# A change to a kernel

A Trainium2 kernel in raw Bass. Each change is traced through the code before it is run; then its result is given, and at the end why.

## The inputs

The reference program's inputs, by name, type and shape:

~~~text
x: float32 [2, 1024, 256]
ctx_1024: float32 [2, 77, 256]
L0_attn_Wq: float32 [256, 256]
L0_attn_bq: float32 [256]
L0_attn_Wk: float32 [256, 256]
L0_attn_bk: float32 [256]
L0_attn_Wv: float32 [256, 256]
L0_attn_bv: float32 [256]
L0_attn_q_scale: float32 [16]
L0_attn_q_bias: float32 [16]
L0_attn_k_scale: float32 [16]
L0_attn_k_bias: float32 [16]
L0_attn_v_scale: float32 [16]
L0_attn_v_bias: float32 [16]
L0_attn_Wo: float32 [256, 256]
L0_attn_bo: float32 [256]
L0_xattn_Wq: float32 [256, 256]
L0_xattn_bq: float32 [256]
L0_xattn_Wk: float32 [256, 256]
L0_xattn_bk: float32 [256]
L0_xattn_Wv: float32 [256, 256]
L0_xattn_bv: float32 [256]
L0_xattn_Wo: float32 [256, 256]
L0_xattn_bo: float32 [256]
L0_ffn_router_w: float32 [8, 256]
L0_ffn_router_b: float32 [8]
L0_ffn_expert_w: float32 [8, 256, 256]
L0_ffn_expert_b: float32 [8, 256]
L1_attn_qkv_w: float32 [256, 768]
L1_attn_qkv_b: float32 [768]
L1_attn_out_w: float32 [256, 256]
L1_attn_out_b: float32 [256]
L1_xattn_Wq: float32 [256, 256]
L1_xattn_bq: float32 [256]
L1_xattn_Wk: float32 [256, 256]
L1_xattn_bk: float32 [256]
L1_xattn_Wv: float32 [256, 256]
L1_xattn_bv: float32 [256]
L1_xattn_gamma: float32 [256]
L1_xattn_beta: float32 [256]
L1_ffn_Wr: float32 [256, 8]
L1_ffn_br: float32 [8]
L1_ffn_W1: float32 [8, 256, 1024]
L1_ffn_b1: float32 [8, 1024]
L1_ffn_W2: float32 [8, 1024, 256]
L1_ffn_b2: float32 [8, 256]
~~~

## The kernel

This version passes the check below. Parts that the changes do not touch are left out, as marked.

~~~python
from contextlib import ExitStack
import concourse.bass as bass
from concourse import mybir
F32 = mybir.dt.float32
BF16 = mybir.dt.bfloat16
I32 = mybir.dt.int32
U32 = mybir.dt.uint32
ALU = mybir.AluOpType
ACT = mybir.ActivationFunctionType
AX = mybir.AxisListType
P = 128
B, S, D = 2, 1024, 256
KD = D // P
NH, HD = 16, 16
T = B * S // P
TB = T // B
C = 77
E, F = 8, 1024
KF = F // P
BANK = 512
G = 4
NG = NH // G
NU = B * NG
# ... lines 24 to 27 left out
NSLOT = len(QUERY_PARTS)
KS = NSLOT * HD
KM = KS + 2
NST = 3
PR = 8
SCALE = HD ** -0.5
# ... lines 34 to 36 left out
NTB = 4
# ... lines 38 to 40 left out
class Region:
    def __init__(self, arena, size):
        self.arena, self.size, self.at = arena, size, 0
    def f32(self, n):
        a = self.at
        self.at += n
        assert self.at <= self.size, (self.at, self.size)
# ... lines 48 to 50 left out
def fills(causal):
    out = []
    for i in range(TB):
        keys = (i + 1) * P if causal else S
        for k in range(0, keys, BANK):
            out.append((i, k // BANK, min(BANK, keys - k)))
    return out
def build(nc, a, out):
    ctx = ExitStack()
    with ctx:
        sems = {}
        KEPT = ("const", "w_in", "xw_in", "kblk", "xv", "xs_clear", "x_in", "out", "e0_x")
        def sem(name):
            if name not in sems:
                sems[name] = nc.alloc_semaphore(name)
            return sems[name]
        SIZE = 53200
        arena = ctx.enter_context(nc.sbuf_tensor("arena", [P, SIZE], F32))
        PS = ctx.enter_context(nc.psum_tensor("banks", [P, 8, BANK], F32))
# ... lines 70 to 72 left out
        parts_dram = [scratch(f"parts{l}", [2, NPART, B * D, S], BF16) for l in range(2)]
        v_dram = [scratch(f"v{l}", [NU, P, TB, G * SLOT]) for l in range(2)]
# ... lines 75 to 79 left out
        hT = R.f32(KD * B * S).rearrange("p (k n) -> p k n", k=KD)
        ident = R.f32(P)
        identb = R.bf16(P)
# ... lines 83 to 85 left out
        future = R.bf16(P)
        futureT = R.bf16(P)
# ... lines 88 to 91 left out
        count = R.f32(32)
        order = R.f32(E)
        hmask = R.f32(8)
        base_mark = R.at
# ... lines 96 to 112 left out
        work_mark = R.at
        W0_IN, XW_IN, W_IN = 16 * 12, 16 * (8 + 2 * 5), 16 * 13
        CONST = 17
        def prepare(block):
            R.at = work_mark
# ... lines 118 to 129 left out
            def _(sp):
# ... lines 131 to 136 left out
                for i, n in enumerate(("Wq", "Wk", "Wv")):
                    load(w_qkv[0][:, 0:KD, i * D:(i + 1) * D], a[f"L0_attn_{n}"].rearrange("(k p) n -> p k n", p=P), "w0_in")
                for i, n in enumerate(("bq", "bk", "bv")):
                    load(w_qkv[0][:, 2, i * D:(i + 1) * D], a[f"L0_attn_{n}"].partition_broadcast(P), "w0_in")
                for i, n in enumerate("qkv"):
# ... lines 142 to 169 left out
            def _(pool):
# ... lines 171 to 178 left out
                pool.iota(count, pattern=[[1, 32]], base=0, channel_multiplier=0,
# ... lines 180 to 189 left out
                pool.affine_select(out=future, in_=tmp, compare_op=ALU.is_ge, fill=MASKED, base=0,
                                   pattern=[[-1, P]], channel_multiplier=1).then_inc(sem("const"), 1)
                pool.affine_select(out=futureT, in_=tmp, compare_op=ALU.is_ge, fill=MASKED, base=0,
# ... lines 193 to 196 left out
                pool.tensor_copy(identb, ident).then_inc(sem("const"), 1)
            @block.vector
            def _(dve):
                dve.wait_ge(sem("w0_in"), W0_IN)
                flat = w_qkv[0].rearrange("p k (h d) -> p (k h) d", d=HD)
                dve.tensor_reduce(cmean, flat, AX.X, ALU.add).then_inc(sem("centre"), 1)
# ... lines 203 to 208 left out
            def _(pe):
# ... lines 210 to 227 left out
                for l in range(2):
                    for half in range(KD):
                        if n >= 2:
                            pe.wait_ge(sem("kt"), n - 1)
# ... lines 232 to 247 left out
            def _(dve):
# ... lines 249 to 261 left out
                for l in range(2):
                    for half in range(KD):
# ... lines 264 to 266 left out
                        dve.tensor_scalar(kt_raw[:, 0, :], PS[:, 3 + n % 2, 0:B * C], xk_b[l][:, half:half + 1], None,
                                          ALU.add).then_inc(sem("kt"), 1)
                        dve.wait_ge(sem("kt"), n + 1)
# ... lines 270 to 364 left out
        def qkv0(block):
            s = "q0"
            R.at = work_mark
            parts = [R.bf16(NPART * 4 * S).rearrange("p (n c t) -> p n c t", n=NPART, c=4) for _ in range(B)]
# ... lines 369 to 371 left out
            ub = [R.f32(BANK) for _ in range(3)]
# ... lines 373 to 380 left out
            def _(pe):
                pe.wait_ge(sem("centre"), 3)
                for i in range(T + 4):
                    if i < T:
# ... lines 385 to 388 left out
                        for n0, nw in ((0, BANK), (BANK, 3 * D - BANK)):
                            for k in range(KD):
                                mm = pe.matmul(PS[:, b0 + n0 // BANK, 0:nw], hT[:, k, i * P:(i + 1) * P],
                                               w_qkv[0][:, k, n0:n0 + nw], start=(k == 0), stop=(k == KD - 1))
                        mm.then_inc(sem(s + "_ps"), 1)
                    if i >= 4:
                        t = i - 4
                        pe.wait_ge(sem(s + "_n"), t + 1)
# ... lines 397 to 402 left out
            def _(dve):
                dve.wait_ge(sem("centre"), 3)
                for i in range(T + 2):
# ... lines 406 to 413 left out
                    if 1 <= i <= T:
                        t = i - 1
                        dve.wait_ge(sem(s + "_sq"), t + 1)
                        dve.tensor_reduce(ss[t % 4], sq[t % 2].rearrange("p (h d) -> p h d", d=HD), AX.X,
# ... lines 418 to 434 left out
            def _(pool):
                for v in vt:
                    pool.memset(v[:, :, HD:SLOT], 1.0).then_inc(sem(s + "_vpad"), 1)
                def norm(t):
# ... lines 439 to 446 left out
                    pool.tensor_tensor(c3[:, 0:2], c3[:, 0:2], ln_bias[:, 0:2].unsqueeze(2).to_broadcast([P, 2, NH, HD]),
                                       ALU.add).then_inc(sem(s + "_n"), 1)
# ... lines 449 to 474 left out
        def qkv1(block):
            s = "q1"
            R.at = work_mark
            parts = [R.bf16(NPART * 4 * S).rearrange("p (n c t) -> p n c t", n=NPART, c=4) for _ in range(B)]
            u_bufs = [R.f32(BANK) for _ in range(3)]
            vt = [R.f32(NH * SLOT).rearrange("p (h s) -> p h s", h=NH) for _ in range(2)]
            def where(i):
                b, m, half = i // 8, (i % 8) // 2, i % 2
                return b, m, half
            def source(i):
                b, m, half = where(i)
                return PS[:, 4 + i % 2, :], b_qk1[:, m:m + 1], s + "_ps", i + 1
            def dest(i, n):
                b, m, half = where(i)
                return parts[b][:, n, m, half * BANK:(half + 1) * BANK]
            act_split, pool_split = split_chunks(s, parts, u_bufs, source, dest)
            @block.tensor
            def _(pe):
                pe.wait_ge(sem("w_in"), W_IN)
                pe.wait_ge(sem("ln3_hT"), T)
                for i in range(16):
                    b, m, half = where(i)
                    if i >= 2:
                        pe.wait_ge(sem(s + "_s1"), i - 1)
                    for k in range(KD):
                        mm = pe.matmul(PS[:, 4 + i % 2, :], w_qkv[1][:, k, m * P:(m + 1) * P],
                                       hT[:, k, b * S + half * BANK:b * S + (half + 1) * BANK],
                                       start=(k == 0), stop=(k == KD - 1))
                    mm.then_inc(sem(s + "_ps"), 1)
                    if i >= 2:
                        pe.wait_ge(sem(s + "_v"), i - 1)
                    for k in range(KD):
                        mm = pe.matmul(PS[:, i % 2, 0:D], hT[:, k, i * P:(i + 1) * P], w_qkv[1][:, k, 2 * D:3 * D],
                                       start=(k == 0), stop=(k == KD - 1))
                    mm.then_inc(sem(s + "_vps"), 1)
            @block.scalar
            def _(act):
                act.wait_ge(sem("w_in"), W_IN)
                for i in range(17):
                    act_split(act, i)
            @block.gpsimd
            def _(pool):
                pool.wait_ge(sem("e0_x"), T)
                for v in vt:
                    pool.memset(v[:, :, HD:SLOT], 1.0).then_inc(sem(s + "_vpad"), 1)
                for i in range(17):
                    pool_split(pool, i)
            @block.vector
            def _(dve):
                dve.wait_ge(sem("w_in"), W_IN)
                for t in range(T):
                    dve.wait_ge(sem(s + "_vps"), t + 1)
                    if t >= 2:
                        dve.wait_ge(sem(f"{s}_vst{t % 2}"), 16 * (t // 2))
                    else:
                        dve.wait_ge(sem(s + "_vpad"), 2)
                    dve.tensor_tensor(vt[t % 2][:, :, 0:HD], PS[:, t % 2, 0:D].rearrange("p (h d) -> p h d", d=HD),
                                      w_qkv[1][:, 2, 2 * D:3 * D].rearrange("p (h d) -> p h d", d=HD),
                                      ALU.add).then_inc(sem(s + "_v"), 1)
            @block.sync
            def _(sp):
                for t in range(T):
                    sp.wait_ge(sem(s + "_v"), t + 1)
                    b = t // TB
                    sp.dma_start(v_dram[1][b * NG:(b + 1) * NG, :, t % TB, :].rearrange("g p n -> p g n"),
                                 vt[t % 2].rearrange("p (g j) s -> p g (j s)", g=NG)).then_inc(sem(f"{s}_vst{t % 2}"), 16)
                for b in range(B):
                    store_parts(sp, s, 1, b, parts)
        def attention(block, l, causal):
            s, q = f"a{l}", f"q{l}"
            R.at = work_mark
            qst = [R.bf16(G * S).rearrange("p (j t) -> p j t", j=G) for _ in range(NST)]
            kst = [R.bf16(G * S).rearrange("p (j t) -> p j t", j=G) for _ in range(NST)]
            spare = hT.rearrange("p k n -> p (k n)")
            VW = TB * G * SLOT
            vst = [spare[:, r * VW:(r + 1) * VW].rearrange("p (t j s) -> p t j s", t=TB, j=G) for r in range(NST)]
            prob = [R.f32(S) for _ in range(PR)]
            osb = spare[:, NST * VW:NST * VW + S]
            m2 = R.f32(G * TB * 2).rearrange("p (j t a) -> p j t a", j=G, a=2)
            mx = R.f32(G * TB).rearrange("p (j t) -> p j t", j=G)
            mh = R.bf16(2 * G * TB)
            mhl = mh.rearrange("p (c j t) -> p c j t", c=2, j=G)
            mT = R.bf16(P)
            rs = R.f32(TB * G).rearrange("p (t j) -> p t j", t=TB)
# ... lines 559 to 573 stand in the diff
            def _(sp):
                def load(u):
                    r = u % NST
                    if u >= NST:
                        sp.wait_ge(sem(s + "_pv"), (u - NST + 1) * TB)
                    for slot in range(NSLOT):
                        for st, qk, part in ((qst, 0, QUERY_PARTS[slot]), (kst, 1, KEY_PARTS[slot])):
                            sp.dma_start(st[r][slot * HD:(slot + 1) * HD],
                                         parts_dram[l][qk, part].rearrange("(u j d) t -> u d j t", j=G, d=HD)[u]
                                         ).then_inc(sem(f"{s}_in{r}"), 16)
                    sp.dma_start(vst[r].rearrange("p t j s -> p (t j s)"),
                                 v_dram[l].rearrange("u p t n -> u p (t n)")[u]).then_inc(sem(f"{s}_in{r}"), 16)
                sp.wait_ge(sem(q + "_parts"), PARTS_ST)
                for r in range(2):
                    sp.wait_ge(sem(f"{q}_vst{r}"), 16 * T // 2)
                for u in range(NST):
                    load(u)
                sp.wait_ge(sem(s + "_ones"), NST)
                for u in range(NU):
                    sp.wait_ge(sem(s + "_mT"), u + 1)
                    sp.dma_start(qst[u % NST][KS:KM], mT[0:2 * G * TB]).then_inc(sem(s + "_rows"), 16)
                    if 1 <= u <= NU - NST:
# ... lines 596 to 702 stand in the diff
                    act.copy(osb, opsum).then_inc(sem(s + "_o"), 1)
                unit(0, first=True)
                with act.Fori(1, NU) as u:
                    unit(u)
                copy_out(NU - 1)
            @block.vector
            def _(dve):
# ... lines 710 to 716 stand in the diff
                    dve.wait_ge(sem(s + "_mx"), u + 1)
                    dve.tensor_scalar(mhl[:, 0], mx, -1.0, None, ALU.mult).then_inc(sem(s + "_mhi"), 1)
# ... lines 719 to 730 stand in the diff
                    dve.reciprocal(rs, o[:, :, :, HD]).then_inc(sem(s + "_rs"), 1)
                    dve.wait_ge(sem(s + "_rs"), u + 1)
                    PW = TB * P
                    dst = ctx[:, pair * PW:(pair + 1) * PW] if isinstance(pair, int) else ctx[:, bass.ds(pair * PW, PW)]
                    dst = dst.rearrange("p (t a j d) -> p t a j d", t=TB, a=2, j=G)[:, :, half]
                    dve.tensor_tensor(dst, o[:, :, :, 0:HD],
                                      rs.unsqueeze(3).to_broadcast([P, TB, G, HD]), ALU.mult).then_inc(sem(s + "_n"), 1)
                dve.wait_ge(sem(q + "_parts"), PARTS_ST)
                for r in range(2):
                    dve.wait_ge(sem(f"{q}_vst{r}"), 16 * T // 2)
                for r in range(NST):
                    dve.memset(kst[r][KS:KM].rearrange("p j t -> p (j t)"), 1.0).then_inc(sem(s + "_ones"), 1)
                dve.memset(m2.rearrange("p j t a -> p (j t a)"), LOWEST).then_inc(sem(s + "_m2"), 1)
                dve.wait_ge(sem(s + "_m2"), 1)
                dve.nop().then_inc(sem(s + "_n"), 1)
                for f in range(NF):
                    reduce(0, f)
                maxima(0, first=True)
                for f in range(AHEAD):
                    reduce(1, f)
                def unit(u, pair=None, half=None, before_last=False):
                    for f in range(AHEAD, NF):
                        reduce(u + 1, f)
                        if f == OUT_FILL and pair is not None:
                            normalize(u - 1, pair, half)
                    maxima(u + 1)
                    if not before_last:
                        for f in range(AHEAD):
                            reduce(u + 2, f)
                unit(0)
                with dve.Fori(0, NU // 2 - 2) as i:
                    unit(i * 2 + 1, i, 0)
                    unit(i * 2 + 2, i, 1)
                unit(NU - 3, NU // 2 - 2, 0)
                unit(NU - 2, NU // 2 - 2, 1, before_last=True)
                normalize(NU - 2, NU // 2 - 1, 0)
                normalize(NU - 1, NU // 2 - 1, 1)
        def project(block, l):
            s, at, lns = f"p{l}", f"a{l}", ("ln0", "ln3")[l]
            R.at = work_mark
            ct = [R.f32(KD * P).rearrange("p (k n) -> p k n", k=KD) for _ in range(2)]
            blocks = ctx.rearrange("p (b k t n) -> p b k t n", b=B, k=KD, t=TB)
            @block.tensor
            def _(pe):
                pe.wait_ge(sem("w_in"), W_IN)
                pe.wait_ge(sem(at + "_n"), NU + 1)
                def turn(t):
                    if t >= 2:
                        pe.wait_ge(sem(s + "_ct"), t - 1)
                    for k in range(KD):
                        mm = pe.transpose(PS[:, t % 2, k * P:(k + 1) * P], blocks[:, t // TB, k, t % TB, :], ident)
                    mm.then_inc(sem(s + "_ctp"), 1)
                turn(0)
                for t in range(T):
                    if t + 1 < T:
                        turn(t + 1)
                    pe.wait_ge(sem(s + "_ct"), t + 1)
                    if t >= 2:
                        pe.wait_ge(sem(s + "_x"), t - 1)
                    for k in range(KD):
                        mm = pe.matmul(PS[:, 2 + t % 2, 0:D], ct[t % 2][:, k, :], w_out[l][:, k, :],
                                       start=(k == 0), stop=(k == KD - 1))
                    mm.then_inc(sem(s + "_y"), 1)
            @block.scalar
            def _(act):
                for t in range(T):
                    act.wait_ge(sem(s + "_ctp"), t + 1)
                    if t >= 2:
                        act.wait_ge(sem(s + "_y"), t - 1)
                    act.copy(ct[t % 2], PS[:, t % 2, 0:D].rearrange("p (k n) -> p k n", k=KD)).then_inc(sem(s + "_ct"), 1)
            @block.vector
            def _(dve):
                dve.wait_ge(sem(lns + "_xb"), 1)
                for t in range(T):
                    dve.wait_ge(sem(s + "_y"), t + 1)
                    dve.tensor_tensor(x[:, t, :], x[:, t, :], PS[:, 2 + t % 2, 0:D], ALU.add).then_inc(sem(s + "_x"), 1)
        def cross(block, l, top):
            s, lns = f"x{l}", ("ln1", "ln4")[l]
            R.at = work_mark
            cell = R.f32(2 * 10).rearrange("p (r n) -> p r n", r=2)
# ... lines 811 to 827 left out
            def late(v):
                return not isinstance(v, int) or v > 0
            def inside(t):
                return not isinstance(t, int) or 0 <= t < T
            def each(body):
# ... lines 833 to 842 left out
            def _(pe):
# ... lines 844 to 856 left out
                def scores(t, r, b):
# ... lines 858 to 860 left out
                    for h0, hn, bank, col in GROUPS:
                        kb = kblk[l][:, b, h0 // 8, h0 % 8:h0 % 8 + hn, :]
                        mm = pe.matmul(PS[:, bank, col:col + hn * C], qt[r][:, h0 // 8, :],
                                       kb.rearrange("p j c -> p (j c)"), start=True, stop=True)
# ... lines 865 to 873 left out
                def context(t, r, b):
# ... lines 875 to 877 left out
                    for g in range(NG):
                        for j in range(G):
                            mm = pe.matmul(PS[SLOT * j:SLOT * (j + 1), OB, g * P:(g + 1) * P], xv[l][0:C, b, g * G + j, :],
                                           wT[r][0:C, g * G + j, :], start=True, stop=True)
                    mm.then_inc(sem(s + "_op"), 1)
                def turn_context(t, r):
                    pe.wait_ge(sem(s + "_ot"), t + 1)
                    if late(t):
                        pe.wait_ge(sem(s + "_n"), t)
# ... lines 887 to 889 left out
                def output(t, r):
                    pe.wait_ge(sem(s + "_n"), t + 1)
# ... lines 892 to 920 left out
            def _(act):
# ... lines 922 to 932 left out
                def body(act, t, r):
                    o = 1 - r
                    if top and inside(t - 1):
                        act.wait_ge(sem(s + "_d2"), t)
                        act.activation(left[o], left[o], ACT.Exp, scale=SCALE).then_inc(sem(s + "_e2"), 1)
# ... lines 938 to 942 left out
                    if top and inside(t + 1):
# ... lines 944 to 947 left out
                        for c0, bank, nb, w in OUTS:
                            act.copy(sc[o].rearrange("p h c -> p (h c)")[:, c0:c0 + nb * w].rearrange("p (a n) -> p a n", a=nb),
                                     PS[:, bank:bank + nb, 0:w]).then_inc(sem(s + "_scout"), 1)
# ... lines 951 to 953 left out
                    if inside(t):
                        act.wait_ge(sem(s + "_d"), t + 1)
                        act.activation(ex[r], ex[r], ACT.Exp, scale=SCALE if top else 1.0).then_inc(sem(s + "_e"), 1)
# ... lines 957 to 966 left out
                each(body)(act)
            @block.gpsimd
            def _(pool):
# ... lines 970 to 984 left out
                each(body)(pool)
            @block.vector
            def _(dve):
# ... lines 988 to 1011 left out
                def maxima(t, r):
# ... lines 1013 to 1015 left out
                    for c0, bank, nb, w in OUTS:
                        dve.tensor_scalar(sc[r].rearrange("p h c -> p (h c)")[:, c0:c0 + nb * w].rearrange("p (a n) -> p a n", a=nb),
                                          PS[:, bank:bank + nb, 0:w], -3.4028234e38, None, ALU.max).then_inc(sem(s + "_scout"), 1)
                    dve.wait_ge(sem(s + "_scout"), t * 2 + 2)
                    dve.tensor_reduce(m8[r][:, 0, :, 0], sc[r], AX.X, ALU.max).then_inc(sem(s + "_m"), 1)
                def normalize(t, r):
# ... lines 1022 to 1032 left out
                    dve.tensor_tensor(cx[r].rearrange("p (h d) -> p h d", h=NH), o[:, :, 0:HD],
                                      rs[r].unsqueeze(2).to_broadcast([P, NH, HD]), ALU.mult).then_inc(sem(s + "_n"), 1)
                def body(dve, t, r):
# ... lines 1036 to 1046 left out
                    if l == 0 and inside(t - 3):
                        dve.wait_ge(sem(s + "_y"), t - 2)
                        row = x[:, t - 3, :] if isinstance(t, int) else x[:, bass.ds(t - 3, 1), :].rearrange("p a d -> p (a d)")
                        dve.tensor_tensor(row, row, PS[:, QB, D:2 * D], ALU.add).then_inc(sem(s + "_xd"), 1)
                each(body)(dve)
            if l == 1:
                @block.sync
                def _(sp):
                    def store(t, r):
                        sp.wait_ge(sem(s + "_n"), t + 1)
# ... lines 1057 to 1101 left out
        def moe(block, l, free_sem, free_val):
            s, lns = f"e{l}", ("ln2", "ln5")[l]
            big = l == 1
            R.at = base_mark if big else work_mark
# ... lines 1106 to 1113 left out
            c1, c2, c3 = R.f32(E), R.f32(E), R.f32(E)
# ... lines 1115 to 1144 left out
            bias_rows = [scratch(f"bias{l}{i}", [NPART, n], BF16) for i, (_, _, _, _, n) in enumerate(bias_names)]
# ... lines 1146 to 1208 left out
            def _(act):
                act.wait_ge(sem(s + "_ld"), 1)
                act.activation(tb, ta, ACT.Exp).then_inc(sem(s + "_le"), 1)
            @block.vector
            def _(dve):
# ... lines 1214 to 1234 left out
                link(dve.tensor_reduce(m1, lg, AX.X, ALU.max))
# ... lines 1236 to 1239 left out
                link(dve.tensor_reduce(posf, lg, AX.X, ALU.max))
# ... lines 1241 to 1243 left out
                link(dve.tensor_reduce(m1, tb, AX.X, ALU.add))
# ... lines 1245 to 1249 left out
                while d < T:
# ... lines 1251 to 1256 left out
                link(dve.tensor_scalar(c1, total, 1.0 / P, None, ALU.mult))
                link(dve.tensor_tensor(cmp1[:, 0:E, :], c1.unsqueeze(2).to_broadcast([P, E, T]),
                                       count[:, 0:T].unsqueeze(1).to_broadcast([P, E, T]), ALU.is_gt))
                link(dve.tensor_reduce(nt, cmp1[:, 0:E, :], AX.X, ALU.add))
                a0, a1 = nt, c2
                d = 1
                while d < E:
# ... lines 1264 to 1269 left out
                link(dve.tensor_tensor(c1, ends, nt, ALU.subtract))
                link(dve.tensor_scalar(c1, c1, float(P), None, ALU.mult))
                link(dve.tensor_tensor(lg, cur, tot, ALU.subtract))
                link(dve.tensor_tensor(lg, lg, c1.unsqueeze(1).to_broadcast(te), ALU.add))
                link(dve.tensor_tensor(lg, lg, PS[:, 6, 0:T * E].rearrange("p (t e) -> p t e", t=T), ALU.add))
                link(dve.tensor_tensor(lg, lg, oh, ALU.mult))
                link(dve.tensor_reduce(posf, lg, AX.X, ALU.add))
                dve.tensor_copy(posi, posf).then_inc(sem(s + "_pos"), 1)
                ee = cmp1.rearrange("p e j -> p (e j)")[:, 0:24 * E].rearrange("p (s e) -> p s e", s=24)
                link(dve.tensor_tensor(ee, ends.unsqueeze(1).to_broadcast([P, 24, E]),
                                       count[:, 0:24].unsqueeze(2).to_broadcast([P, 24, E]), ALU.is_le))
                link(dve.tensor_reduce(eidf, ee, AX.X, ALU.add))
# ... lines 1282 to 1284 left out
            def _(pool):
# ... lines 1286 to 1288 left out
                for t in range(T):
                    pool.indirect_dma_start(
                        out=xs_dram[l], out_offset=bass.IndirectOffsetOnAxis(ap=posi[:, t:t + 1], axis=0),
                        in_=h[:, t, :], in_offset=None).then_inc(sem(s + "_sc"), 16)
# ... lines 1293 to 1303 left out
            def late(v):
                return not isinstance(v, int) or v > 0
            def inside(t):
                return not isinstance(t, int) or 0 <= t < NS
            def each(eng, body):
# ... lines 1309 to 1317 left out
            def expert(t):
                return eid[0:1, t:t + 1] if isinstance(t, int) else eid[0:1, bass.ds(t, 1)]
            @block.sync
            def _(sp):
                sp.wait_ge(sem(s + "_sc"), 16 * T)
# ... lines 1323 to 1329 left out
                AHEAD = NTB + 1
                for t in range(AHEAD):
                    load(t, t % NTB)
                for t in range(NTB):
                    load(t + AHEAD, (t + AHEAD) % NTB)
                    store(t, t)
                with sp.Fori(1, (NS - AHEAD) // NTB) as i:
                    for r in range(NTB):
                        load(i * NTB + r + AHEAD, (r + AHEAD) % NTB)
                        store(i * NTB + r, r)
                for t in range((NS - AHEAD) // NTB * NTB, NS):
                    if t + AHEAD < NS:
                        load(t + AHEAD, (t + AHEAD) % NTB)
                    store(t, t % NTB)
            @block.tensor
            def _(pe):
# ... lines 1346 to 1358 left out
                def hidden(t, r):
# ... lines 1360 to 1363 left out
                    for half in range(2):
                        ps = PS[:, 2 + half, :]
                        for k in range(KD):
                            pe.matmul(ps, xsT[r][:, k, :], W1[:, bass.ds(e * (KD * F) + k * F + half * BANK, BANK)],
                                      start=(k == 0), stop=False)
                        mm = pe.matmul(ps, onesb[0:NPART, :], b1[:, bass.ds(e * F + half * BANK, BANK)], start=False, stop=True)
# ... lines 1370 to 1400 left out
                each(pe, step)
            @block.scalar
            def _(act):
# ... lines 1404 to 1420 left out
                each(act, step)
            @block.vector
            def _(dve):
# ... lines 1424 to 1434 left out
                each(dve, step)
# ... lines 1436 to 1439 left out
        with nc.Block() as block:
# ... lines 1441 to 1444 left out
            attention(block, 0, causal=False)
# ... lines 1446 to 1453 left out
        with nc.Block() as block:
# ... lines 1455 to 1457 left out
            attention(block, 1, causal=True)
# ... lines 1459 to 1469 left out
def kernel(**inputs):
# ... lines 1471 to 1476 left out
    for name, value in inputs.items():
# ... lines 1478 to 1480 left out
    out = nc.dram_tensor("decoded", (B, S, D), F32, kind="ExternalOutput").ap()
# ... lines 1482 to 1484 left out
~~~

## The check

Each version is built for the chip and then run in the instruction-level simulator with its race detector on. The run must end, and the outputs must be finite and agree with the reference within bounds. A version can fail by a data race, a semaphore race, a deadlock, NaN or inf, wrong values, a read of memory that it has not written, or a refusal by the build. The simulator fills memory that was never written with NaN and refuses most reads of bytes that still belong to an earlier tile.

## Change 1, to the kernel above

~~~diff
--- before.py
+++ after.py
@@ -559,15 +559,24 @@
             head_fills = fills(causal)
             unit_fills = [(j, *f) for j in range(G) for f in head_fills]
             NF = len(unit_fills)
-            RING = NF + 2
-            STEPS = G * TB
+            NBK = 3
+            RING = -(-(NF + 1) // NBK) * NBK
             AHEAD = NF // 4
-            assert RING % 2 == 0
-            score = [PS[:, 2:4, :].rearrange("p a n -> p (a n)"), PS[:, 4:6, :].rearrange("p a n -> p (a n)")]
+            items = []
+            for kt in range(TB):
+                lo = kt * P if causal else 0
+                for j in range(G):
+                    for c0 in range(0, S, BANK):
+                        if c0 + BANK > lo:
+                            items.append((kt, j, max(lo, c0), c0 + BANK))
+            NI = len(items)
+            SRING = -(-NI // NBK) * NBK
+            if SRING == RING:
+                SRING += NBK
+            upto_kt = [sum(1 for it in items if it[0] <= kt) for kt in range(TB)]
+            PVW = 4 * BANK
+            WORK = sum(c1 - c0 for _, _, c0, c1 in items) + BANK + 2 * (TB - 1) * PVW
             opsum = PS[:, 6:8, :].rearrange("p a n -> p (a n)")
-            cost = [(TB - st // G if causal else TB) for st in range(STEPS)]
-            done = [sum(cost[:st]) / sum(cost) for st in range(STEPS + 1)]
-            OUT_STEP = 2
             OUT_FILL = AHEAD + NF // 8
             IN = 16 * (2 * NSLOT + 1)
             @block.sync
@@ -596,107 +605,116 @@
                         load(u - 1 + NST)
             @block.tensor
             def _(pe):
-                def pass1(u, r, f):
-                    if not (isinstance(u, int) and u * RING + f < 2):
-                        pe.wait_ge(sem(s + "_red"), u * RING + f - 1)
+                def count(u, each, more=0):
+                    return u[0] * (NST * each) + (u[1] * each + more)
+                def after(u, k):
+                    return u[0], u[1] + k
+                def pass1(u, f):
+                    r = u[1] % NST
+                    if not (isinstance(u[0], int) and u[0] == 0 and u[1] == 0 and f < NBK):
+                        pe.wait_ge(sem(s + "_red"), count(u, RING, f - NBK + 1))
                     if f < NF:
                         j, i, kb, w = unit_fills[f]
                         diag = causal and kb == i * P // BANK
-                        mm = pe.matmul(PS[:, f % 2, 0:w], qst[r][0:KS, j, i * P:(i + 1) * P],
+                        mm = pe.matmul(PS[:, f % NBK, 0:w], qst[r][0:KS, j, i * P:(i + 1) * P],
                                        kst[r][0:KS, j, kb * BANK:kb * BANK + w], start=True, stop=not diag)
                         if diag:
-                            mm = pe.matmul(PS[:, f % 2, w - P:w], identb, future, start=False, stop=True)
+                            mm = pe.matmul(PS[:, f % NBK, w - P:w], identb, future, start=False, stop=True)
                         mm.then_inc(sem(s + "_fill"), 1)
                     else:
-                        pe.wait_ge(sem(s + "_mh"), u + 1)
-                        pe.transpose(PS[0:2 * G * TB, 0, 0:P // 2].bitcast(BF16), mh, identb).then_inc(sem(s + "_fill"), 2)
-                def pass2(u, r, st, bank):
-                    kt, j = st // G, st % G
+                        pe.wait_ge(sem(s + "_mh"), count(u, 1, 1))
+                        pe.transpose(PS[0:2 * G * TB, f % NBK, 0:P // 2].bitcast(BF16), mh, identb
+                                     ).then_inc(sem(s + "_fill"), RING - NF)
+                def pass2(u, n):
+                    r = u[1] % NST
+                    kt, j, c0, c1 = items[n]
+                    pe.wait_ge(sem(s + "_exp"), count(u, SRING, n + 1))
+                    diag = causal and c0 == kt * P
+                    bank = PS[:, NBK + n % NBK, 0:c1 - c0]
+                    mm = pe.matmul(bank, kst[r][0:KM, j, kt * P:(kt + 1) * P], qst[r][0:KM, j, c0:c1],
+                                   start=True, stop=not diag)
+                    if diag:
+                        mm = pe.matmul(bank[:, 0:P], identb, futureT, start=False, stop=True)
+                    mm.then_inc(sem(s + "_sc"), 1)
+                def pv(u, kt, bank):
+                    r = u[1] % NST
                     lo = kt * P if causal else 0
                     c0, c1 = max(lo, bank * BANK), (bank + 1) * BANK
-                    first = c0 == lo
-                    if c0 >= c1:
-                        return
-                    if first:
-                        pe.wait_ge(sem(s + "_exp"), u * STEPS + st + 1)
-                    diag = causal and first
-                    mm = pe.matmul(score[st % 2][:, c0:c1], kst[r][0:KM, j, kt * P:(kt + 1) * P],
-                                   qst[r][0:KM, j, c0:c1], start=True, stop=not diag)
-                    if diag:
-                        mm = pe.matmul(score[st % 2][:, lo:lo + P], identb, futureT, start=False, stop=True)
-                    if bank == 1:
-                        mm.then_inc(sem(s + "_sc"), 1)
-                def pv(u, r, kt):
-                    pe.wait_ge(sem(s + "_exp"), u * STEPS + (kt + 1) * G + 2)
-                    if kt == 0:
-                        pe.wait_ge(sem(s + "_n"), u + 1)
-                    lo = kt * P if causal else 0
-                    for bank in range(2):
-                        c0, c1 = max(lo, bank * BANK), (bank + 1) * BANK
-                        if c0 >= c1:
-                            continue
+                    if c0 < c1:
+                        pe.wait_ge(sem(s + "_exp"), count(u, SRING, upto_kt[kt] + NBK))
+                        if kt == 0 and bank == 0:
+                            pe.wait_ge(sem(s + "_n"), count(u, 1, 1))
                         lastk = TB - 1 if not causal or bank == 1 else BANK // P - 1
                         for j in range(G):
                             mm = pe.matmul(opsum[SLOT * j:SLOT * (j + 1), c0:c1], vst[r][:, kt, j, :],
                                            prob[(kt * G + j) % PR][:, c0:c1], start=(kt == 0), stop=(kt == lastk))
-                    mm.then_inc(sem(s + "_pv"), 1)
+                        if bank == 1:
+                            mm.then_inc(sem(s + "_pv"), 1)
                 def turn_output(u):
-                    pe.wait_ge(sem(s + "_o"), u + 2)
+                    pe.wait_ge(sem(s + "_o"), count(u, 1, 2))
                     for t in range(TB):
                         mm = pe.transpose(opsum[:, t * P:(t + 1) * P], osb[:, t * P:(t + 1) * P], ident)
                     mm.then_inc(sem(s + "_ot"), 1)
                 pe.wait_ge(sem("const"), CONST)
                 pe.wait_ge(sem(s + "_in0"), IN)
                 for f in range(NF + 1):
-                    pass1(0, 0, f)
+                    pass1((0, 0), f)
                 pe.wait_ge(sem(s + "_in1"), IN)
                 for f in range(AHEAD):
-                    pass1(1, 1, f)
-                def unit(u, r, n1=None, n2=None):
-                    r1, r2 = (r + 1) % NST, (r + 2) % NST
-                    pe.wait_ge(sem(s + "_rows"), (u + 1) * 16)
+                    pass1((0, 1), f)
+                def unit(u, n1=None, n2=None):
+                    r2 = (u[1] + 2) % NST
+                    pe.wait_ge(sem(s + "_rows"), count(u, 16, 16))
                     queue = []
                     if n1 is not None:
-                        queue += [(u + 1, r1, f) for f in range(AHEAD, NF + 1)]
+                        queue += [(after(u, 1), f) for f in range(AHEAD, NF + 1)]
                     if n2 is not None:
                         pe.wait_ge(sem(f"{s}_in{r2}"), n2)
-                        queue += [(u + 2, r2, f) for f in range(AHEAD)]
-                    at = 0
-                    for st in range(STEPS):
-                        for bank in range(2):
-                            upto = round(len(queue) * (done[st] + (done[st + 1] - done[st]) * (bank + 1) / 2))
-                            while at < upto:
-                                pass1(*queue[at])
-                                at += 1
-                            pass2(u, r, st, bank)
-                        if st == OUT_STEP:
-                            turn_output(u - 1)
-                        if st % G == 1 and st > G:
-                            pv(u, r, st // G - 1)
-                    pv(u, r, TB - 1)
+                        queue += [(after(u, 2), f) for f in range(AHEAD)]
+                    at, past = 0, 0
+                    def first_pass(columns):
+                        nonlocal at, past
+                        while at < min(1, (past + columns / 2) / WORK) * len(queue):
+                            pass1(*queue[at])
+                            at += 1
+                        past += columns
+                    for n, (kt, j, c0, c1) in enumerate(items):
+                        first_pass(c1 - c0)
+                        pass2(u, n)
+                        begun = n + 1 - (upto_kt[kt - 1] if kt else 0)
+                        size = upto_kt[kt] - n - 1 + begun
+                        if kt == 0 and begun == size // 2:
+                            first_pass(BANK)
+                            turn_output(after(u, -1))
+                        if kt and begun in (size // 2, size):
+                            first_pass(PVW)
+                            pv(u, kt - 1, begun // size)
+                    first_pass(2 * WORK)
+                    pv(u, TB - 1, 0)
+                    pv(u, TB - 1, 1)
                 with pe.Fori(0, 2) as i:
                     for r in range(NST):
-                        unit(i * NST + r, r, IN, (i + 1 + (r + 2) // NST) * IN)
-                unit(6, 0, IN)
-                unit(7, 1)
-                turn_output(NU - 1)
+                        unit((i, r), IN, (i + 1 + (r + 2) // NST) * IN)
+                unit((2, 0), IN)
+                unit((2, 1))
+                turn_output((2, 1))
             @block.scalar
             def _(act):
-                act.nop().then_inc(sem(s + "_exp"), 2)
+                act.nop().then_inc(sem(s + "_exp"), NBK)
                 def unit(u, first=False):
-                    for st in range(STEPS):
-                        kt = st // G
-                        act.wait_ge(sem(s + "_sc"), u * STEPS + st + 1)
+                    for n, (kt, j, c0, c1) in enumerate(items):
+                        act.wait_ge(sem(s + "_sc"), u * NI + n + 1)
                         if not (first and kt < 2):
                             act.wait_ge(sem(s + "_pv"), u * TB + kt - 1)
-                        lo = kt * P if causal else 0
-                        act.activation(prob[st % PR][:, lo:S], score[st % 2][:, lo:S], ACT.Exp,
+                        act.activation(prob[(kt * G + j) % PR][:, c0:c1], PS[:, NBK + n % NBK, 0:c1 - c0], ACT.Exp,
                                        scale=SCALE).then_inc(sem(s + "_exp"), 1)
-                        if st == 0:
+                        if n == 1:
                             if first:
                                 act.nop().then_inc(sem(s + "_o"), 1)
                             else:
                                 copy_out(u - 1)
+                    if SRING > NI:
+                        act.nop().then_inc(sem(s + "_exp"), SRING - NI)
                 def copy_out(u):
                     act.wait_ge(sem(s + "_pv"), (u + 1) * TB)
                     act.wait_ge(sem(s + "_ot"), u + 1)
@@ -710,7 +728,7 @@
                 def reduce(u, f):
                     j, i, kb, w = unit_fills[f]
                     dve.wait_ge(sem(s + "_fill"), u * RING + f + 1)
-                    dve.tensor_reduce(m2[:, j, i, kb:kb + 1], PS[:, f % 2, 0:w], AX.X, ALU.max).then_inc(sem(s + "_red"), 1)
+                    dve.tensor_reduce(m2[:, j, i, kb:kb + 1], PS[:, f % NBK, 0:w], AX.X, ALU.max).then_inc(sem(s + "_red"), 1)
                 def maxima(u, first=False):
                     dve.wait_ge(sem(s + "_red"), u * RING + NF)
                     dve.tensor_tensor(mx, m2[:, :, :, 0], m2[:, :, :, 1], ALU.max).then_inc(sem(s + "_mx"), 1)
@@ -719,12 +737,12 @@
                     dve.wait_ge(sem(s + "_mhi"), u + 1)
                     dve.scalar_tensor_tensor(out=mhl[:, 1], in0=mx, scalar=-1.0, in1=mhl[:, 0], op0=ALU.mult,
                                              op1=ALU.subtract).then_inc(sem(s + "_mh"), 1)
-                    dve.wait_ge(sem(s + "_fill"), u * RING + NF + 2)
+                    dve.wait_ge(sem(s + "_fill"), (u + 1) * RING)
                     if not first:
                         dve.wait_ge(sem(s + "_rows"), 16 * u)
-                    dve.tensor_copy(mT[0:2 * G * TB], PS[0:2 * G * TB, 0, 0:P // 2].bitcast(BF16)).then_inc(sem(s + "_mT"), 1)
+                    dve.tensor_copy(mT[0:2 * G * TB], PS[0:2 * G * TB, NF % NBK, 0:P // 2].bitcast(BF16)).then_inc(sem(s + "_mT"), 1)
                     dve.wait_ge(sem(s + "_mT"), u + 1)
-                    dve.nop().then_inc(sem(s + "_red"), 2)
+                    dve.nop().then_inc(sem(s + "_red"), RING - NF)
                 def normalize(u, pair, half):
                     o = opsum.rearrange("p (t j s) -> p t j s", t=TB, j=G)
                     dve.wait_ge(sem(s + "_ot"), u + 2)
~~~

### Trace

1. Hunks in diff order.
 - Setup: `NBK = 3`, a padded `RING`, `items`, `SRING`, `upto_kt`, `WORK`. Fills use PSUM banks 0 to 2, scores banks 3 to 5, and `opsum` keeps 6 and 7. `OUT_STEP` is gone, `OUT_FILL` stays.
 - PE: units become pairs `(i, r)`. `pass1`, `pass2`, `pv` and `turn_output` get new counts on `_red`, `_exp`, `_sc`, `_n`, `_o`. `first_pass` paces the queue of fills by columns.
 - ACT: one exp per item, with `_exp` starting at 3 and a trailing nop of `SRING - NI`.
 - DVE: `reduce` reads `f % NBK`, and the transpose is read from bank `NF % NBK`. `_fill` and `_red` are padded by `RING - NF`.

2. Constants. T = 2048/128 = 16, TB = 8, G = 4, NG = 4, NU = 8, AHEAD = NF//4.
 - Layer 0, not causal: 16 fills per head, NF = 64, RING = 66, AHEAD = 16, OUT_FILL = 16 + 8 = 24. NI = 8*4*2 = 64. SRING is first 66, equal to RING, so it becomes 69.
 - Layer 1, causal: NF = 4*(4 + 8) = 48, RING = 51, AHEAD = 12, OUT_FILL = 18, NI = 32 + 16 = 48, SRING = 48.

3. Is a fill bank reused before its reduce? Fill f waits `_red` at u*RING + f - 2, which is f - 3 reduced, the last user of that bank.
 - Across units in layer 0: fill 0 waits 64 of the previous unit, which covers fill 63 in bank 0. Fill 1 waits 65, which only the nop of 2 supplies. That nop follows `dve.wait_ge(sem(s + "_mT"), u + 1)`, so bank 1, holding the transpose (64 % 3 = 1), has been copied.
 - In layer 1 the transpose is in bank 0 and fill 0 waits 49, again past the nop.
 - `_fill` advances by 64 + 2 = 66, and `maxima` waits (u+1)*66. The fill rings hold.

4. Are the unit pairs right? `count((i, r), each, more)` is (3i + r)*each + more. `after((i, 2), 1)` is (i, 3), which counts as 3i + 3, and `u[1] % NST` gives slot 0. The loop covers units 0 to 5, then (2,0) is 6 and (2,1) is 7. `turn_output(after(u, -1))` at unit 0 waits `_o` at 1, met by `act.nop().then_inc(sem(s + "_o"), 1)`. Indexing agrees with the old code.

5. Score banks within a unit: item n waits `_exp` at u*SRING + n + 1, and `_exp` after item n-3 is 3 + u*SRING + n - 2, the same number. Within the unit the bank is free.

6. Score banks across units in layer 0: ACT ends a unit with `act.nop().then_inc(sem(s + "_exp"), SRING - NI)`, an increment of 5, with no wait on the last exp before it. The Trainium skill's page on PSUM says a nop is a sequencer instruction whose increment can fire while earlier engine work is in flight.
 - With item 63 still running, `_exp` can stand at 3 + u*69 + 63 + 5.
 - `pv(u, 7)` waits 3 + u*69 + 64, which that value meets, so its matmul can read `prob` of item 63 too early. Item 0 of the next unit, writing bank 3, also waits no more than that while item 63 (63 % 3 = 0) is read from bank 3.
 - This is a possible race of semaphore and data, dependent on timing. Layer 1 has no such nop.

7. Does the new pacing still issue enough fills before PE blocks? The cycle to test: `pv(u, 0, 0)` waits `pe.wait_ge(sem(s + "_n"), count(u, 1, 1))`, that is u + 1. `_n` has 1 from the starting nop and 1 per `normalize`, so `normalize(u-1)` is needed. On DVE that runs in `unit(u)` only at `if f == OUT_FILL and pair is not None`, after `reduce(u + 1, 24)`. That reduce waits `_fill` for fill 24 of unit u+1. So PE must issue fill 24 of u+1 before `pv(u, 0, 0)`.

8. Where `pv(u, 0, 0)` stands in layer 0: size is 8, so for kt = 1 it follows begun = 4, item n = 11. WORK = 64*512 + 512 + 2*7*2048 = 61952. By then `past` counts 12 items and one BANK, 6656, and the call `first_pass(PVW)` tests against (6656 + 1024)/61952 = 0.12397.

9. Middle trip, units 1 to 5: the queue holds fills 16 to 64 of u+1, 49 entries, and fills 0 to 15 of u+2, 16 entries, 65 in all. 65 * 0.12397 = 8.06, so `at` reaches 9. Entries 0 to 8 are fills 16 to 24. Fill 24 is issued as the very last one, so these units get through.

10. Unit 6, `unit((2, 0), IN)`: `n2` is None, so the queue holds only 49 entries. 49 * 0.12397 = 6.07, so `at` reaches 7. Issued are entries 0 to 6, fills 16 to 22 of unit 7. Fills 23 and 24 are not issued.
 - PE now waits in `pv` for `_n` at 7, which needs `normalize(5)`.
 - DVE is in `unit(NU - 2, NU // 2 - 2, 1, before_last=True)`, so u = 6 and `normalize(5)` comes after `reduce(7, 24)`. It stops at `reduce(7, 23)`, on `_fill` at 7*66 + 24.
 - Fill 23 stands behind the blocked wait on PE's own queue. A wait blocks its stream, and TensorE's matmuls stay in program order, so no later fill can pass it.
 - Fills 0 to 15 of unit 7 came in unit 5's queue, so nothing else supplies 23.

11. Does another increment release either side? `_n` is incremented in attention only by the starting nop and by `normalize`. `_fill` is incremented only by `pass1`. ACT only goes on with exps of issued items. Nothing breaks the cycle.

12. The old pacing at the same place: st = 5, done = 6/32, round(49 * 0.1875) = 9, fills 16 to 24. It reached fill 24 exactly, which explains OUT_FILL. The new WORK charges the context matmuls, so the early share shrank while `OUT_FILL` stayed.

13. Layer 1 for completeness: WORK = 18432 + 512 + 28672 = 47616, and past = 4096 + 512 + 1792 = 6400. (6400 + 1024)/47616 = 0.156, times 37 entries is 5.77, so 6 fills, 12 to 17. Fill 18 is needed, and the same cycle would close there.

14. Last unit: unit 7 has an empty queue. DVE runs `normalize(6)` unconditionally after `_ot` at 8, which `turn_output` supplies before `pv`. It would be sound if reached.

15. Weighing: the nop of step 6 is a race that depends on timing. The cycle of steps 7 to 11 depends on no schedule: in layer 0, unit 6, PE waits for `_n` while DVE waits for fill 23. The forecast is a hang there, with a report on the `_exp` nop as the lesser possibility.

Verdict before the run: it deadlocks (chance of passing: 3 in 100).

### Result

The version failed with a semaphore race.

~~~text
SemaphoreRace: PE (I-2153) waits for semaphore $159 a0_exp >= 67, which can be met by Activation (I-4117) (incremented it to 65), Activation (I-4120) (incremented it to 66), Activation (I-4123) (incremented it to 67) and also by Activation (I-4124) (incremented it to 72): on hardware the wait may pass after either.
~~~

## Trying a fix

Step 6 found it: `I-4124` is the trailing nop, raising `a0_exp` to 72 unordered after the exps ending at 67, the count PE `I-2153` needs. ACT must wait for those exps first. Steps 7 to 11, 13 add a deadlock; its cure is an earlier `OUT_FILL`.

~~~diff
--- before.py
+++ after.py
@@ -578,5 +578,5 @@
             WORK = sum(c1 - c0 for _, _, c0, c1 in items) + BANK + 2 * (TB - 1) * PVW
             opsum = PS[:, 6:8, :].rearrange("p a n -> p (a n)")
-            OUT_FILL = AHEAD + NF // 8
+            OUT_FILL = AHEAD + NF // 16
             IN = 16 * (2 * NSLOT + 1)
             @block.sync
@@ -715,4 +715,5 @@
                                 copy_out(u - 1)
                     if SRING > NI:
+                        act.wait_ge(sem(s + "_exp"), u * SRING + NI + NBK)
                         act.nop().then_inc(sem(s + "_exp"), SRING - NI)
                 def copy_out(u):
~~~

The new wait stands at u*69 + 67, so the 5 from the nop come after every exp. `OUT_FILL` becomes 20 and 15; unit 6 has issued fills up to 22 and 17 before `pv` waits for `_n`. `turn_output` follows only fills up to 18 and 14, so `normalize` cannot block it by holding back later reduces. What remains is some other unordered pair that the first message hid; that seems the smaller likelihood. Chance of passing: 85 in 100.

The patched version passed the check.

The run confirms that the patched version passes with both edits together; it was not run on a chip. The ACT wait puts the nop after all the exps of its unit, so it cures the race. It gives up ACT's moving past the nop before the last exp is done. No run tested `OUT_FILL` alone, so the deadlock and its cure rest on the count.

## Why change 1 failed

The rule is the Trainium skill's, on its PSUM page: a nop is a sequencer instruction, and its increment is no completion signal. PE issues item 63 after waiting for 64, which needs the exp of item 60 only, so items 61 to 63 may be pending when the nop counts; 64 + 5 = 69 already passes the wait of the last `pv`. The earlier passing kernel had no trailing nop; each exp added 1.

A chip could be harmed: `pv` could read `prob` early, and item 0 of the next unit, which waits for 70, could write bank 3 while item 63 is read (not run).

The trace in hindsight. Step 6 found the cause; step 15 misranked it, calling it "a race that depends on timing" and putting the hang first. The stated check includes a race detector, which judges order, and the wait stands at the end of unit 0, six units before the hang. Both were printed.

The hang of steps 7 to 11 recounts correctly, but no run showed it: the first run ended on the race, and the patched version lowers `OUT_FILL` to 20 in layer 0 and 15 in layer 1, fills that unit 6 has already issued by then.

To carry over. When a count is padded by an increment on a nop, check that the nop is ordered after the engine work issued before it that a wait counts, by a wait or an explicit drain before the nop, or that it is ordered after that wait itself; or let the last engine instruction carry the increment. Rank an unordered increment by where its wait is first met, not by how likely the bad timing is.
